# A change to a kernel

A Trainium2 kernel in Tile. Each change is traced through the code before it is run; then its result is given, and at the end why.

## The inputs

The reference program's inputs, by name, type and shape:

~~~text
x: float32 [64, 256, 256]
adj: float32 [64, 256, 256]
L0_gnn_w_se: float32 [3, 256]
L0_gnn_b_se: float32 [3]
L0_gnn_conv1_w: float32 [256, 256, 1]
L0_gnn_bn1_g: float32 [256]
L0_gnn_bn1_b: float32 [256]
L0_gnn_bn1_m: float32 [256]
L0_gnn_bn1_v: float32 [256]
L0_gnn_conv2_w: float32 [256, 256, 17]
L0_gnn_bn2_g: float32 [256]
L0_gnn_bn2_b: float32 [256]
L0_gnn_bn2_m: float32 [256]
L0_gnn_bn2_v: float32 [256]
L0_gnn_w_msg: float32 [256, 256]
L0_gnn_b_msg: float32 [256]
L0_gnn_w_ih: float32 [768, 512]
L0_gnn_b_ih: float32 [768]
L0_gnn_w_hh: float32 [768, 256]
L0_gnn_b_hh: float32 [768]
L1_gnn_W_rel: float32 [256, 256]
L1_gnn_b_rel: float32 [256]
L1_gnn_W_root: float32 [256, 256]
L1_gnn_ln_gamma: float32 [256]
L1_gnn_ln_beta: float32 [256]
~~~

## The kernel

This version passes the check below. Lines that stand in the diff are not repeated here, as marked.

~~~python
import math
from contextlib import ExitStack
import numpy as np
import concourse.bass as bass
import concourse.tile as tile
from concourse import mybir
from concourse.masks import make_identity
from concourse._compat import with_exitstack
F32 = mybir.dt.float32
AF = mybir.ActivationFunctionType
ALU = mybir.AluOpType
P = 128
B, N, D = 64, 256, 256
C = D // P
TAPS, PAD = 17, 8
EPS = 1e-5
R_MSG, R_REL, R_GAMMA, R_BETA, R_IH, R_HH = 0, 256, 512, 768, 1024, 1792
R_ALL = 2560
M, T = 16, 32
BG = 8
NB = B // BG
PI = math.pi
def leaf_angles(phi, m):
# ... lines 24 to 42 stand in the diff
    a = th - PI / 2 if q else th
    return math.tan(a), math.cos(a), q
@with_exitstack
def gnn_two_layers(
    ctx: ExitStack,
    tc: tile.TileContext,
    x: bass.AP,
    adjT: bass.AP,
    w1T: bass.AP,
    w2T: bass.AP,
    wseT: bass.AP,
    wmsgT: bass.AP,
    wihT: bass.AP,
    whhT: bass.AP,
    wrel: bass.AP,
    wroot: bass.AP,
    chan: bass.AP,
    rows: bass.AP,
    bse: bass.AP,
    out: bass.AP,
):
    nc = tc.nc
    const = ctx.enter_context(tc.tile_pool(name="const", bufs=1))
    work = ctx.enter_context(tc.tile_pool(name="work", bufs=2))
    psum = ctx.enter_context(tc.tile_pool(name="psum", bufs=8, space=bass.MemoryType.PSUM))
    def bank(name):
        return psum.tile([P, 512], F32, tag="ps", name=name)
    def stt(o, in0, s, in1, op0=ALU.mult, op1=ALU.add):
        nc.vector.scalar_tensor_tensor(o, in0, s, in1, op0=op0, op1=op1)
    ident = const.tile([P, P], F32)
    make_identity(nc, ident)
    mhalf = const.tile([P, 8], F32)
    nc.vector.memset(mhalf, -0.5)
    ones = const.tile([P, P], F32)
    nc.vector.memset(ones, 1.0)
    tm = tap_matrix()
    tb = np.zeros((2 * TAPS, 2 * NM), np.float32)
    tb[:TAPS, :NM] = tm
    tb[TAPS:, NM:] = tm
    tb_dram = nc.inline_tensor(tb, name="tap_matrix")
    ab = np.zeros((4, 2), np.float32)
    ab[:3, 0] = 1.0
    ab[3, 1] = 1.0
    ab_dram = nc.inline_tensor(ab, name="last_row_one")
    def x_by_tiles(b, q):
        t = work.tile([P, 4, D], F32, tag="xb", name="xb")
        nc.sync.dma_start(
            out=t, in_=x[b * BG:(b + 1) * BG].rearrange("g (t j) d -> (g t) j d", j=M)[:, 4 * q:4 * q + 4, :])
        return t
    def weight(src, k, n, name, eng, at=None):
        t = const.tile([P, k // P, n], F32, name=name) if at is None else at
        eng.dma_start(out=t, in_=src.rearrange("(c p) n -> p c n", p=P))
        return t
    w1 = weight(w1T, D, D, "w1", nc.scalar)
    chan_sb = const.tile([P, 8, C], F32)
    nc.scalar.dma_start(out=chan_sb, in_=chan)
    tap_sb = const.tile([2 * TAPS, 2 * NM], F32)
    nc.scalar.dma_start(out=tap_sb, in_=tb_dram.ap())
    lone = const.tile([4, 2], F32)
    nc.scalar.dma_start(out=lone, in_=ab_dram.ap())
    wms = const.tile([P, C, D + 4], F32)
    nc.vector.memset(wms[:, :, D + 3:], 0.0)
    nc.scalar.dma_start(out=wms[:, :, :D], in_=wmsgT.rearrange("(c p) n -> p c n", p=P))
    nc.scalar.dma_start(out=wms[:, :, D:D + 3], in_=wseT.rearrange("(c p) n -> p c n", p=P))
    bse_row = const.tile([P, 3], F32)
    nc.scalar.dma_start(out=bse_row, in_=bse.rearrange("r o -> o r").to_broadcast([P, 3]))
    bmsg = const.tile([P, D], F32)
    nc.scalar.dma_start(out=bmsg, in_=rows[:, R_MSG:R_MSG + D].to_broadcast([P, D]))
    brel = const.tile([P, D], F32)
    nc.scalar.dma_start(out=brel, in_=rows[:, R_REL:R_REL + D].to_broadcast([P, D]))
    brzn = const.tile([P, 4 * D], F32)
    nc.scalar.dma_start(out=brzn[:, :3 * D], in_=rows[:, R_IH:R_IH + 3 * D].to_broadcast([P, 3 * D]))
    nc.scalar.dma_start(out=brzn[:, 3 * D:], in_=rows[:, R_HH + 2 * D:R_HH + 3 * D].to_broadcast([P, D]))
    bhh = work.tile([P, 2 * D], F32, tag="rz", name="bhh")
    nc.scalar.dma_start(out=bhh, in_=rows[:, R_HH:R_HH + 2 * D].to_broadcast([P, 2 * D]))
    nc.vector.tensor_add(brzn[:, :2 * D], brzn[:, :2 * D], bhh)
    gb = const.tile([P, 2, C], F32)
    nc.scalar.dma_start(out=gb, in_=rows[:, R_GAMMA:R_GAMMA + 2 * D].rearrange("o (v c p) -> p (o v) c", p=P, c=C))
    bn_scale, bn_shift = [], []
    for i in range(2):
        g_, b_, m_, v_ = (chan_sb[:, 4 * i + j, :] for j in range(4))
        sc = const.tile([P, C], F32, name=f"bnsc{i}")
        sh = const.tile([P, C], F32, name=f"bnsh{i}")
        tmp = const.tile([P, C], F32, name=f"bntmp{i}")
        nc.gpsimd.tensor_scalar_add(tmp, v_, EPS)
        nc.gpsimd.tensor_tensor(sc, tmp, mhalf[:, :C], ALU.pow)
        nc.vector.tensor_mul(sc, sc, g_)
        nc.vector.tensor_mul(sh, m_, sc)
        nc.vector.tensor_sub(sh, b_, sh)
        bn_scale.append(sc)
        bn_shift.append(sh)
    bn2_row = const.tile([P, 2, D], F32)
    for i, v in enumerate((bn_scale[1], bn_shift[1])):
        ps = bank("ps_row")
        for c in range(C):
            dg = work.tile([P, P], F32, tag="dg", name="dg", bufs=1)
            nc.vector.tensor_scalar(dg, ident, v[:, c:c + 1], None, ALU.mult)
            nc.tensor.matmul(ps[:, c * P:(c + 1) * P], ones, dg, start=True, stop=True)
# ... lines 141 to 183 stand in the diff
            cs.append(c)
            br, bi = sl(re + k * size + h, h), sl(im + k * size + h, h)
# ... lines 186 to 195 stand in the diff
            while m < n and abs(cs[m] - cs[k]) < 1e-12:
                m += 1
            for base, t in ((re, t_re), (im, t_im)):
                a = halves(base + k * size, m - k, size, False)
# ... lines 200 to 237 stand in the diff
            levels.append([a for p_ in levels[-1] for a in (p_ / 2, p_ / 2 + PI)])
# ... lines 239 to 259 stand in the diff
            for c in range(C):
                ps = bank("ps_xTc")
# ... lines 262 to 267 stand in the diff
                ps = bank("ps_c1")
                for c in range(C):
# ... lines 270 to 366 stand in the diff
                    nc.tensor.transpose(ps[:, j * P:(j + 1) * P], X[:, V + 4 * q + j, o * P:(o + 1) * P], ident)
                pv = ps.rearrange("p (j g t) -> p j g t", j=4, g=BG)
                for h in range(2):
# ... lines 370 to 376 stand in the diff
    whh = weight(whhT, D, 3 * D, "whh", nc.scalar)
    wrr = const.tile([P, C, 2 * D], F32)
    nc.scalar.dma_start(out=wrr[:, :, :D], in_=wrel.rearrange("(c p) n -> p c n", p=P))
# ... lines 380 to 392 stand in the diff
            for n in range(C):
# ... lines 394 to 401 stand in the diff
                nc.tensor.matmul(ps[:, :D + 4], XT[k][:, c, m * P:(m + 1) * P], wms[:, c, :],
                                 start=(c == 0), stop=(c == C - 1))
            nc.vector.tensor_add(st[:, m, 0:3], ps[:, D:D + 3], bse_row)
# ... lines 405 to 430 stand in the diff
        ps = bank("ps_nmp")
        for d in range(C):
            for m in range(C):
# ... lines 434 to 460 stand in the diff
        stt(w, nn, 4.0, w)
        mv = work.tile([P, C, 2], F32, tag="mv", name="mv", bufs=4)
        for n in range(C):
            stats(mv, n, w[:, n, :])
        q = work.tile([P, 2, C], F32, tag="q", name="q", bufs=4)
        nc.gpsimd.tensor_scalar(q[:, 0, :], mv[:, :, 1], 4 * EPS, None, ALU.add)
        nc.gpsimd.tensor_scalar(q[:, 1, :], mv[:, :, 1], 1 + EPS, 4 * EPS * EPS, ALU.mult, ALU.add)
        nc.gpsimd.tensor_tensor(q, q, mhalf[:, :2 * C].rearrange("p (a c) -> p a c", a=2), ALU.pow)
# ... lines 469 to 486 stand in the diff
            for n in range(C):
                q = c * N + n * P
                nc.tensor.transpose(ps[:, q:q + P], H[k][:, n, c * P:(c + 1) * P], ident)
# ... lines 490 to 495 stand in the diff
            ps = bank("ps_out")
            for c in range(C):
# ... lines 498 to 505 stand in the diff
            for m in range(C):
# ... lines 507 to 512 stand in the diff
            stats(mv, n, y[:, n, :])
        q = work.tile([P, C], F32, tag="q3", name="q3", bufs=4)
        sh = work.tile([P, C], F32, tag="sh", name="sh3", bufs=4)
        nc.gpsimd.tensor_scalar(q, mv[:, :, 1], EPS / 4, None, ALU.add)
# ... lines 517 to 580 stand in the diff
           L1_gnn_W_rel, L1_gnn_b_rel, L1_gnn_W_root, L1_gnn_ln_gamma, L1_gnn_ln_beta):
    import concourse.bacc as bacc
    from concourse.bass_utils import run_bass_kernel_spmd
    a = np.asarray
    laid_out = {
        "x": a(x),
        "adjT": a(adj).transpose(0, 2, 1),
        "w1T": a(L0_gnn_conv1_w)[:, :, 0].T,
        "w2T": a(L0_gnn_conv2_w).transpose(1, 2, 0).reshape(C, P, TAPS, D),
        "wseT": a(L0_gnn_w_se).T,
        "wmsgT": a(L0_gnn_w_msg).T,
        "wihT": a(L0_gnn_w_ih).T,
        "whhT": a(L0_gnn_w_hh).T,
        "wrel": a(L1_gnn_W_rel),
        "wroot": a(L1_gnn_W_root),
        "chan": np.stack([a(v).reshape(C, P) for v in (
            L0_gnn_bn1_g, L0_gnn_bn1_b, L0_gnn_bn1_m, L0_gnn_bn1_v,
            L0_gnn_bn2_g, L0_gnn_bn2_b, L0_gnn_bn2_m, L0_gnn_bn2_v)]).transpose(2, 0, 1),
        "rows": np.concatenate([a(v) for v in (
            L0_gnn_b_msg, L1_gnn_b_rel, L1_gnn_ln_gamma, L1_gnn_ln_beta,
            L0_gnn_b_ih, L0_gnn_b_hh)]).reshape(1, R_ALL),
        "bse": a(L0_gnn_b_se).reshape(3, 1),
    }
    nc = bacc.Bacc("TRN2", target_bir_lowering=False, num_devices=1)
    arrays, args = {}, []
    for name, v in laid_out.items():
        v = np.ascontiguousarray(v)
        arrays[f"in_{name}_dram"] = v
        args.append(nc.dram_tensor(f"in_{name}_dram", v.shape, mybir.dt.from_np(v.dtype), kind="ExternalInput").ap())
    args.append(nc.dram_tensor("out_0_dram", (B, N, D), F32, kind="ExternalOutput").ap())
    with tile.TileContext(nc) as tc:
        gnn_two_layers(tc, *args)
    r = run_bass_kernel_spmd(nc, [arrays], core_ids=[0])
    return r.results[0]["out_0_dram"]
~~~

## The check

Each version is built for the chip and then run in the instruction-level simulator with its race detector on. The run must end, and the outputs must be finite and agree with the reference within bounds. A version can fail by a data race, a semaphore race, a deadlock, NaN or inf, wrong values, a read of memory that it has not written, or a refusal by the build. The simulator fills memory that was never written with NaN and refuses most reads of bytes that still belong to an earlier tile. Tile gives a tile its slot at its first write; tiles of one tag take their slots in the order in which the code first writes them, while other ready work may be reordered; a deadlock over slots is found when the kernel is built.

## Change 1, to the kernel above

~~~diff
--- before.py
+++ after.py
@@ -24,19 +24,22 @@
     if m == 1:
         return [phi]
     return leaf_angles(phi / 2, m // 2) + leaf_angles(phi / 2 + PI, m // 2)
-V, U, S, SLOTS = 0, 16, 32, 40
+V, U, S, S2, SLOTS = 0, 16, 32, 40, 48
+HP_LEN = 4 * C * BG * (M + 1)
+PE_WEIGHT = 0.15
+FRONT = 42.0
 LEAVES = [(V + k, V + 8 + k, a) for k, a in enumerate(leaf_angles(PI / 2, 8))]
 LEAVES += [(U + 8 + k, U + 12 + k, a) for k, a in enumerate(leaf_angles(PI / 2, 4))]
 LEAVES += [(U + 4 + k, U + 6 + k, a) for k, a in enumerate(leaf_angles(PI / 2, 2))]
 LEAVES += [(U + 2, U + 3, PI / 2)]
-NM = 3 * len(LEAVES) + 2
+NM = 3 * len(LEAVES) + 3
 def tap_matrix():
     k = np.arange(TAPS)
     cols = []
     for _, _, a in LEAVES:
         c, d = np.cos(k * a) / (T / 2), -np.sin(k * a) / (T / 2)
         cols += [c, d - c, c + d]
-    cols += [np.ones(TAPS) / T, (-1.0) ** k / T]
+    cols += [np.ones(TAPS) / T, (-1.0) ** k / T, np.zeros(TAPS)]
     return np.stack(cols, 1).astype(np.float32)
 def quarter(th):
     q = th >= PI / 2
@@ -141,43 +144,48 @@
         nc.scalar.copy(bn2_row[:, i, :], ps[:, :D])
     w2m = tc.dram_tile([NM, C, P, D], F32, name="w2m")
     def filters():
+        scale = bn2_row[:2 * NM, 0, :].unsqueeze(1).to_broadcast([2 * NM, 2, D])
         for c in range(C):
             for p0 in range(0, P // 2, 8):
                 wt = work.tile([2 * TAPS, 8, D], F32, tag="xc", name="wt", bufs=3)
                 for h in range(2):
                     q = p0 + h * P // 2
-                    nc.sync.dma_start(out=wt[h * TAPS:(h + 1) * TAPS],
-                                      in_=w2T[c, q:q + 8].rearrange("p k o -> k p o"))
+                    src = w2T[c, q:q + 8].rearrange("p k o -> k p o")
+                    nc.sync.dma_start(out=wt[h * TAPS:h * TAPS + 16], in_=src[:16])
+                    nc.sync.dma_start(out=wt[h * TAPS + 16:(h + 1) * TAPS], in_=src[16:])
                 for k in range(0, 8, 4):
                     wo = work.tile([2 * NM, 4, D], F32, tag="rz", name="wo")
                     for j in range(0, 4, 2):
                         ps = bank("ps_w")
                         nc.tensor.matmul(ps[:2 * NM], tap_sb, wt[:, k + j:k + j + 2, :].rearrange("k p o -> k (p o)"),
                                          start=True, stop=True)
-                        nc.vector.tensor_mul(
-                            wo[:, j:j + 2, :], ps[:2 * NM].rearrange("f (p o) -> f p o", p=2),
-                            bn2_row[:2 * NM, 0, :].unsqueeze(1).to_broadcast([2 * NM, 2, D]))
+                        pv, wv = ps[:2 * NM].rearrange("f (p o) -> f p o", p=2), wo[:, j:j + 2, :]
+                        if j == 0:
+                            nc.vector.tensor_mul(wv, pv, scale)
+                        else:
+                            nc.scalar.copy(wv, pv)
+                            nc.gpsimd.tensor_mul(wv, wv, scale)
                     for h in range(2):
                         q = p0 + h * P // 2 + k
-                        nc.scalar.dma_start(out=w2m[:, c, q:q + 4, :], in_=wo[h * NM:(h + 1) * NM])
-                yield
-    X = const.tile([P, SLOTS, D], F32)
-    HP = []
-    for h in range(2):
-        HP.append(const.tile([P, 4, C, BG, M + 1], F32, name=f"hp{h}"))
-        e = 0 if h == 0 else M
-        nc.gpsimd.memset(HP[h][:, :, :, :, e:e + 1], 0.0)
+                        nc.sync.dma_start(out=w2m[:, c, q:q + 4, :], in_=wo[h * NM:(h + 1) * NM])
+                    yield
+    XF = const.tile([P, S2 * D + 2 * HP_LEN], F32)
+    X = XF[:, :SLOTS * D].rearrange("p (s e) -> p s e", e=D)
+    HP = [XF[:, S2 * D + h * HP_LEN:S2 * D + (h + 1) * HP_LEN].rearrange("p (j c g k) -> p j c g k", j=4, c=C, g=BG)
+          for h in range(2)]
     XC = {}
     def sl(a, n, step=1):
         return X[:, a:a + n] if step == 1 else X[:, a:a + (n - 1) * step + 1:step]
+    def cost(n):
+        return 0.15 + 0.265 * n
     def halves(base, n, size, second):
         v = X[:, base:base + n * size].rearrange("p (n s) e -> p n s e", s=size)
         return v[:, :, size // 2:, :] if second else v[:, :, :size // 2, :]
     def temps(a, n, size):
         return X[:, a:a + n * size].rearrange("p (n s) e -> p n s e", s=size)
-    def split(re, im, size, phis):
+    def split(re, im, size, phis, tmp):
         h, n = size // 2, len(phis)
-        t_re, t_im = S, S + n * h
+        t_re, t_im = tmp, tmp + n * h
         cs = []
         for k, phi in enumerate(phis):
             tan, c, turned = quarter(phi / 2)
@@ -186,10 +194,13 @@
             tr, ti = sl(t_re + k * h, h), sl(t_im + k * h, h)
             if turned:
                 stt(tr, br, -tan, bi, op1=ALU.subtract)
+                yield cost(h)
                 stt(ti, bi, -tan, br)
             else:
                 stt(tr, bi, -tan, br)
+                yield cost(h)
                 stt(ti, br, tan, bi)
+            yield cost(h)
         k = 0
         while k < n:
             m = k
@@ -200,38 +211,45 @@
                 b = halves(base + k * size, m - k, size, True)
                 tt = temps(t + k * h, m - k, h)
                 stt(b, tt, -cs[k], a)
+                yield cost((m - k) * h)
                 stt(a, tt, cs[k], a)
+                yield cost((m - k) * h)
             k = m
-    def merge(re, im, size, phis, scales):
+    def merge(re, im, size, phis, scales, tmp, new):
         h, n = size // 2, len(phis)
-        t_re, t_im = S, S + n * h
+        t_re, t_im = tmp, tmp + n * h
         same = all(abs(x0 - x1) < 1e-12 for s0, s1 in scales for x0, x1 in zip(s0, s1))
         for base, t in ((re, t_re), (im, t_im)):
             a, b = halves(base, n, size, False), halves(base, n, size, True)
             tt = temps(t, n, h)
             if same:
                 nc.vector.tensor_sub(tt, a, b)
+                yield cost(n * h)
                 nc.vector.tensor_add(a, a, b)
+                yield cost(n * h)
                 continue
             assert n == 1 and h % 2 == 0
             for j in range(2):
                 rho = scales[0][1][j] / scales[0][0][j]
                 a2, b2 = sl(base + j, h // 2, 2), sl(base + h + j, h // 2, 2)
                 stt(sl(t + j, h // 2, 2), b2, -rho, a2)
+                yield cost(h // 2)
                 stt(a2, b2, rho, a2)
-        new = []
+                yield cost(h // 2)
         for k, phi in enumerate(phis):
             tan, c, turned = quarter(phi / 2)
             hr, hi = sl(re + k * size + h, h), sl(im + k * size + h, h)
             dr, di = sl(t_re + k * h, h), sl(t_im + k * h, h)
             if turned:
                 stt(hr, dr, -tan, di)
+                yield cost(h)
                 stt(hi, di, -tan, dr, op1=ALU.subtract)
             else:
                 stt(hr, di, tan, dr)
+                yield cost(h)
                 stt(hi, dr, -tan, di)
+            yield cost(h)
             new.append(scales[k][0] + [c * s for s in scales[k][0]])
-        return new
     def tree(phi, size):
         levels = [[phi]]
         while size > 2:
@@ -239,21 +257,95 @@
             size //= 2
         return levels
     TREES = [(V, V + 8, 8), (U + 8, U + 12, 4), (U + 4, U + 6, 2)]
-    def split_all(re, im, size):
+    def split_all(re, im, size, tmp):
         for phis in tree(PI / 2, size):
-            split(re, im, size, phis)
+            yield from split(re, im, size, phis, tmp)
             size //= 2
-            yield
-    def merge_all(re, im, size, result):
+    def merge_all(re, im, size, tmp, result):
         levels = tree(PI / 2, size)
         scales = [[1.0] for _ in range(size)]
         s = 2
         for phis in reversed(levels):
-            scales = merge(re, im, s, phis, [(scales[2 * k], scales[2 * k + 1]) for k in range(len(phis))])
+            new = []
+            yield from merge(re, im, s, phis, [(scales[2 * k], scales[2 * k + 1]) for k in range(len(phis))], tmp, new)
+            scales = new
             s *= 2
-            yield
         result.append(scales[0])
+    def butterflies(pairs):
+        for o, a, b, n, add in pairs:
+            (nc.vector.tensor_add if add else nc.vector.tensor_sub)(sl(o, n), sl(a, n), sl(b, n))
+            yield cost(n)
+    def split_u():
+        yield from butterflies([
+            (S2, U, U + 8, 8, True), (U + 8, U, U + 8, 8, False),
+            (U, S2, S2 + 4, 4, True), (U + 4, S2, S2 + 4, 4, False),
+            (S2, U, U + 2, 2, True), (U + 2, U, U + 2, 2, False),
+            (U, S2, S2 + 1, 1, True), (U + 1, S2, S2 + 1, 1, False)])
+        for re, im, size in TREES[:0:-1]:
+            yield from split_all(re, im, size, S2)
+        yield from butterflies([(S2, U + 8, U + 12, 4, True), (S2 + 4, U + 4, U + 6, 2, True),
+                                (S2 + 6, U + 2, U + 3, 1, True)])
+    def load_w(first, n):
+        t = work.tile([P, 3, C, D], F32, tag="w2", name="w2")
+        nc.sync.dma_start(out=t[:, :n], in_=w2m[first:first + n].rearrange("f c p o -> p f c o"))
+        return t
+    def product(ps, slot, w, m):
+        for c in range(C):
+            nc.tensor.matmul(ps, X[:, slot, c * P:(c + 1) * P], w[:, m, c, :], start=(c == 0), stop=(c == C - 1))
+    def products(first, sums):
+        p1, p2, p3 = bank("ps_k1"), bank("ps_k2"), bank("ps_k3")
+        re, im, _ = LEAVES[first]
+        for k in range(2):
+            w = load_w(3 * (first + k), 3)
+            at = slice(k * D, (k + 1) * D)
+            product(p1[:, at], sums + k, w, 0)
+            product(p2[:, at], re + k, w, 1)
+            product(p3[:, at], im + k, w, 2)
+        def take():
+            k1 = sl(sums, 2).rearrange("p s e -> p (s e)")
+            nc.scalar.copy(k1, p1)
+            nc.vector.tensor_sub(sl(re, 2).rearrange("p s e -> p (s e)"), k1, p3)
+            nc.vector.tensor_add(sl(im, 2).rearrange("p s e -> p (s e)"), k1, p2)
+        return take
+    def last_products():
+        w = load_w(3 * 14, 3)
+        wr = load_w(3 * 15, 2)
+        p1, p2, p3 = bank("ps_k1"), bank("ps_k2"), bank("ps_k3")
+        product(p1[:, :D], S2 + 6, w, 0)
+        product(p1[:, D:], U + 2, w, 1)
+        product(p2[:, :D], U + 3, w, 2)
+        product(p3[:, :D], U, wr, 0)
+        product(p3[:, D:], U + 1, wr, 1)
+        def take():
+            nc.scalar.copy(X[:, S2 + 6, :], p1[:, :D])
+            nc.scalar.copy(X[:, U + 1, :], p3[:, D:])
+            nc.vector.tensor_sub(X[:, U + 2, :], X[:, S2 + 6, :], p2[:, :D])
+            nc.vector.tensor_add(X[:, U + 3, :], X[:, S2 + 6, :], p1[:, D:])
+            nc.vector.tensor_add(X[:, U, :], p3[:, :D], bn2_row[:, 1, :])
+        return take
+    def beside(makes, vector, total):
+        spent, take = 0.0, None
+        for i, make in enumerate(makes):
+            new = make()
+            yield PE_WEIGHT * 5.2
+            if take:
+                take()
+                yield 2 * cost(2)
+            take = new
+            while spent < total * (i + 1) / len(makes):
+                t = next(vector, None)
+                if t is None:
+                    break
+                spent += t
+                yield t
+        for t in vector:
+            yield t
+        take()
+        yield 2 * cost(2)
     def conv(b):
+        for h in range(2):
+            e = 0 if h == 0 else M
+            nc.gpsimd.memset(HP[h][:, :, :, :, e:e + 1], 0.0)
         for q in (0, 2, 1, 3):
             xb = x_by_tiles(b, q)
             xTc = work.tile([P, C, 512], F32, tag="xTc", name="xTc", bufs=1)
@@ -262,6 +354,7 @@
                 for j in range(4):
                     nc.tensor.transpose(ps[:, j * P:(j + 1) * P], xb[:, j, c * P:(c + 1) * P], ident)
                 nc.scalar.copy(xTc[:, c, :], ps)
+            yield PE_WEIGHT
             hp = HP[0] if q >= 2 else HP[1]
             at = 1 if q >= 2 else 0
             for o in range(C):
@@ -270,97 +363,40 @@
                     nc.tensor.matmul(ps, w1[:, c, o * P:(o + 1) * P], xTc[:, c, :], start=(c == 0), stop=(c == C - 1))
                 nc.scalar.activation(hp[:, :, o, :, at:at + M], ps.rearrange("p (j g t) -> p j g t", j=4, g=BG),
                                      AF.Relu, bias=bn_shift[0][:, o:o + 1], scale=bn_scale[0][:, o:o + 1])
-            yield
-            r0 = (4 * q + PAD) % M
-            hv = hp.rearrange("p j c g k -> p (j c g) k")
-            for first, op in ((U + r0, ALU.add), (V + r0, ALU.subtract)):
-                nc.vector.tensor_tensor(sl(first, 4).rearrange("p s (r t) -> p (s r) t", t=M),
-                                        hv[:, :, 0:M], hv[:, :, 1:M + 1], op)
-            yield
-        nc.vector.tensor_add(sl(S, 8), sl(U, 8), sl(U + 8, 8))
-        nc.vector.tensor_sub(sl(U + 8, 8), sl(U, 8), sl(U + 8, 8))
-        nc.vector.tensor_add(sl(U, 4), sl(S, 4), sl(S + 4, 4))
-        nc.vector.tensor_sub(sl(U + 4, 4), sl(S, 4), sl(S + 4, 4))
-        yield
-        nc.vector.tensor_add(sl(S, 2), sl(U, 2), sl(U + 2, 2))
-        nc.vector.tensor_sub(sl(U + 2, 2), sl(U, 2), sl(U + 2, 2))
-        nc.vector.tensor_add(sl(U, 1), sl(S, 1), sl(S + 1, 1))
-        nc.vector.tensor_sub(sl(U + 1, 1), sl(S, 1), sl(S + 1, 1))
-        for re, im, size in TREES[::-1]:
-            yield from split_all(re, im, size)
-        nc.vector.tensor_add(sl(S, 8), sl(V, 8), sl(V + 8, 8))
-        yield
-        def load_w(first, n):
-            t = work.tile([P, 3, C, D], F32, tag="w2", name="w2")
-            nc.sync.dma_start(out=t[:, :n], in_=w2m[first:first + n].rearrange("f c p o -> p f c o"))
-            return t
-        def product(ps, slot, w, m):
-            for c in range(C):
-                nc.tensor.matmul(ps, X[:, slot, c * P:(c + 1) * P], w[:, m, c, :], start=(c == 0), stop=(c == C - 1))
-        def products(first, sums):
-            p1, p2, p3 = bank("ps_k1"), bank("ps_k2"), bank("ps_k3")
-            re, im, _ = LEAVES[first]
-            for k in range(2):
-                w = load_w(3 * (first + k), 3)
-                at = slice(k * D, (k + 1) * D)
-                product(p1[:, at], sums + k, w, 0)
-                product(p2[:, at], re + k, w, 1)
-                product(p3[:, at], im + k, w, 2)
-            k1 = sl(sums, 2)
-            nc.scalar.copy(k1.rearrange("p s e -> p (s e)"), p1)
-            nc.vector.tensor_sub(sl(re, 2).rearrange("p s e -> p (s e)"), k1.rearrange("p s e -> p (s e)"), p3)
-            nc.vector.tensor_add(sl(im, 2).rearrange("p s e -> p (s e)"), k1.rearrange("p s e -> p (s e)"), p2)
-        for k in range(0, 8, 2):
-            products(k, S + k)
-            yield
+                yield PE_WEIGHT * 1.7
+            def fold(r0, hp):
+                hv = hp.rearrange("p j c g k -> p (j c g) k")
+                for first, op in ((V + r0, ALU.subtract), (U + r0, ALU.add)):
+                    nc.vector.tensor_tensor(sl(first, 4).rearrange("p s (r t) -> p (s r) t", t=M),
+                                            hv[:, :, 0:M], hv[:, :, 1:M + 1], op)
+                    yield cost(4)
+            yield from fold((4 * q + PAD) % M, hp)
+        yield from split_all(*TREES[0], S)
+        yield from butterflies([(S, V, V + 8, 8, True)])
+        yield from beside([lambda k=k: products(k, S + k) for k in range(0, 8, 2)], split_u(), 22.0)
         scales = []
-        yield from merge_all(*TREES[0], scales)
-        nc.vector.tensor_add(sl(S, 4), sl(U + 8, 4), sl(U + 12, 4))
-        nc.vector.tensor_add(sl(S + 4, 2), sl(U + 4, 2), sl(U + 6, 2))
-        nc.vector.tensor_add(sl(S + 6, 1), sl(U + 2, 1), sl(U + 3, 1))
-        yield
-        for k in range(8, 14, 2):
-            products(k, S + k - 8)
-            yield
-        w = load_w(3 * 14, 3)
-        wr = load_w(3 * 15, 2)
-        p1, p2, p3 = bank("ps_k1"), bank("ps_k2"), bank("ps_k3")
-        product(p1[:, :D], S + 6, w, 0)
-        product(p1[:, D:], U + 2, w, 1)
-        product(p2[:, :D], U + 3, w, 2)
-        product(p3[:, :D], U, wr, 0)
-        product(p3[:, D:], U + 1, wr, 1)
-        nc.scalar.copy(X[:, S + 6, :], p1[:, :D])
-        nc.vector.tensor_sub(X[:, U + 2, :], X[:, S + 6, :], p2[:, :D])
-        nc.vector.tensor_add(X[:, U + 3, :], X[:, S + 6, :], p1[:, D:])
-        nc.vector.tensor_add(X[:, U, :], p3[:, :D], bn2_row[:, 1, :])
-        nc.scalar.copy(X[:, U + 1, :], p3[:, D:])
-        yield
-        yield from merge_all(*TREES[1], scales)
-        yield from merge_all(*TREES[2], scales)
+        yield from beside([lambda k=k: products(k, S2 + k - 8) for k in range(8, 14, 2)] + [last_products],
+                          merge_all(*TREES[0], S, scales), 28.0)
+        yield from merge_all(*TREES[1], S2, scales)
+        yield from merge_all(*TREES[2], S2, scales)
         sv, s8, s4 = scales
-        nc.vector.tensor_add(sl(S, 1), sl(U, 1), sl(U + 1, 1))
-        nc.vector.tensor_sub(sl(S + 1, 1), sl(U, 1), sl(U + 1, 1))
-        nc.vector.tensor_add(sl(U, 2), sl(S, 2), sl(U + 2, 2))
-        nc.vector.tensor_sub(sl(U + 2, 2), sl(S, 2), sl(U + 2, 2))
+        yield from butterflies([(S2, U, U + 1, 1, True), (S2 + 1, U, U + 1, 1, False),
+                                (U, S2, U + 2, 2, True), (U + 2, S2, U + 2, 2, False)])
         for j in range(2):
-            stt(sl(S + j, 2, 2), sl(U + 4 + j, 2, 2), s4[j], sl(U + j, 2, 2))
-            stt(sl(S + 4 + j, 2, 2), sl(U + 4 + j, 2, 2), -s4[j], sl(U + j, 2, 2))
-        yield
+            stt(sl(S2 + j, 2, 2), sl(U + 4 + j, 2, 2), s4[j], sl(U + j, 2, 2))
+            yield cost(2)
+            stt(sl(S2 + 4 + j, 2, 2), sl(U + 4 + j, 2, 2), -s4[j], sl(U + j, 2, 2))
+            yield cost(2)
         for j in range(4):
-            stt(sl(U + j, 2, 4), sl(U + 8 + j, 2, 4), s8[j], sl(S + j, 2, 4))
-            stt(sl(U + 8 + j, 2, 4), sl(U + 8 + j, 2, 4), -s8[j], sl(S + j, 2, 4))
-        yield
+            stt(sl(U + j, 2, 4), sl(U + 8 + j, 2, 4), s8[j], sl(S2 + j, 2, 4))
+            yield cost(2)
+            stt(sl(U + 8 + j, 2, 4), sl(U + 8 + j, 2, 4), -s8[j], sl(S2 + j, 2, 4))
+            yield cost(2)
         for j in range(8):
             stt(sl(V + j, 2, 8), sl(V + j, 2, 8), sv[j], sl(U + j, 2, 8))
-            if j % 4 == 3:
-                yield
-        for q in (0, 2, 1, 3):
-            xb = x_by_tiles(b, q)
-            nc.vector.tensor_add(sl(V + 4 * q, 4), sl(V + 4 * q, 4), xb)
-        yield
+            yield cost(2)
         xcs = [work.tile([P, C, 4, N], F32, tag="xc", name="xc", bufs=3) for _ in range(2)]
-        for q in range(4):
+        def channels(q):
             for o in range(C):
                 ps = bank("ps_xc")
                 for j in range(4):
@@ -370,7 +406,16 @@
                     nc.scalar.activation(
                         xcs[h][:, o].rearrange("p g (t j) -> p j g t", j=M)[:, 4 * q:4 * q + 4],
                         pv[:, :, 4 * h:4 * h + 4, :], AF.Relu)
-            yield
+                yield 1.0
+        before = None
+        for q in range(4):
+            xb = x_by_tiles(b, q)
+            nc.vector.tensor_add(sl(V + 4 * q, 4), sl(V + 4 * q, 4), xb)
+            yield cost(4)
+            if before:
+                yield from before
+            before = channels(q)
+        yield from before
         for g in range(BG):
             XC[b * BG + g] = (xcs[g // 4], g % 4)
     wih = weight(wihT, 2 * D, 3 * D, "wih", nc.scalar)
@@ -380,13 +425,15 @@
     nc.scalar.dma_start(out=wrr[:, :, D:], in_=wroot.rearrange("(c p) n -> p c n", p=P))
     nc.gpsimd.tensor_scalar(wrr, wrr, 0.5, None, ALU.mult)
     nc.gpsimd.tensor_scalar(brel, brel, 0.5, None, ALU.mult)
-    XG, ADJ, XT, NMP, AT, MSG, X1, H = {}, {}, {}, {}, {}, {}, {}, {}
+    XG, ADJ, XT, NMP, AT, MSG, X1, H, ST, RZ, OUTS = ({} for _ in range(11))
     def load(k):
+        if k >= B:
+            return
         XG[k] = work.tile([P, C, D], F32, tag="x", name="x", bufs=3)
         nc.sync.dma_start(out=XG[k], in_=x[k].rearrange("(c p) d -> p c d", p=P))
         ADJ[k] = work.tile([P, C, N], F32, tag="adj", name="adj", bufs=4)
         nc.sync.dma_start(out=ADJ[k], in_=adjT[k].rearrange("(c p) n -> p c n", p=P))
-    def messages(k):
+    def transposes(k):
         XT[k] = work.tile([P, C, N], F32, tag="xT", name="xT", bufs=3)
         ps = bank("ps_xT")
         for c in range(C):
@@ -394,8 +441,9 @@
                 q = c * N + n * P
                 nc.tensor.transpose(ps[:, q:q + P], XG[k][:, n, c * P:(c + 1) * P], ident)
         nc.scalar.copy(XT[k].rearrange("p c n -> p (c n)"), ps)
+    def messages(k):
         MSG[k] = work.tile([P, C, D], F32, tag="msg", name="msg")
-        st = work.tile([P, C, 4], F32, tag="st", name="st")
+        st = work.tile([P, C, 4], F32, tag="st", name="st", bufs=3)
         for m in range(C):
             ps = bank("ps_msg")
             for c in range(C):
@@ -405,26 +453,31 @@
             nc.vector.tensor_add(MSG[k][:, m, :], ps[:, :D], bmsg)
         nc.scalar.activation(MSG[k], MSG[k], AF.Relu)
         sq = work.tile([P, C, 3], F32, tag="sq", name="sq")
-        ns = work.tile([P, C], F32, tag="ns", name="ns")
+        ns = work.tile([P, C], F32, tag="ns", name="ns", bufs=3)
         nc.gpsimd.tensor_mul(sq, st[:, :, 0:3], st[:, :, 0:3])
         nc.gpsimd.tensor_add(ns, sq[:, :, 0], sq[:, :, 1])
         nc.gpsimd.tensor_add(ns, ns, sq[:, :, 2])
         nc.gpsimd.tensor_scalar(st[:, :, 3], ns, -0.5, None, ALU.mult)
         nc.gpsimd.tensor_scalar(ns, ns, -1.0, None, ALU.mult)
-        return st, ns
-    def distances(k, st, ns):
+        ST[k] = (st, ns)
+    def factors(k):
+        st, ns = ST[k]
         ps = bank("ps_sT")
         for m in range(C):
             nc.tensor.transpose(ps[:4, m * P:(m + 1) * P], st[:, m, :], ident)
         lr = work.tile([4, 2, N], F32, tag="lr", name="lr", bufs=1)
         nc.scalar.activation(lr[:, 0, :], ps[:4, :N], AF.Identity, bias=lone[:, 1:2], scale=lone[:, 0:1])
         nc.vector.tensor_copy(lr[:, 1, :], ps[:4, :N])
+        ST[k] = (lr, ns)
+    def distances(k):
+        lr, ns = ST[k]
         AT[k] = work.tile([P, C, N], F32, tag="AT", name="AT")
         ps = bank("ps_dist")
         for m in range(C):
             nc.tensor.matmul(ps[:, m * N:(m + 1) * N], lr[:, 0, m * P:(m + 1) * P], lr[:, 1, :], start=True, stop=True)
         for m in range(C):
             nc.scalar.activation(AT[k][:, m, :], ps[:, m * N:(m + 1) * N], AF.Exp, bias=ns[:, m:m + 1], scale=2.0)
+    def mask(k):
         nc.vector.tensor_mul(AT[k], AT[k], ADJ[k])
     def passing(k):
         NMP[k] = work.tile([P, C, N], F32, tag="nmp", name="nmp")
@@ -434,27 +487,42 @@
                 nc.tensor.matmul(ps[:, d * N:(d + 1) * N], MSG[k][:, m, d * P:(d + 1) * P], AT[k][:, m, :],
                                  start=(m == 0), stop=(m == C - 1))
         nc.scalar.copy(NMP[k].rearrange("p c n -> p (c n)"), ps)
-    def gates(k, n, rz, gn):
+    def inputs(k, n):
         xc, g = XC[k]
         q = slice(n * P, (n + 1) * P)
-        ins = [xc[:, 0, g, q], xc[:, 1, g, q], NMP[k][:, 0, q], NMP[k][:, 1, q]]
-        prz, pn = bank("ps_rz"), bank("ps_n")
+        return q, [NMP[k][:, 0, q], NMP[k][:, 1, q], xc[:, 0, g, q], xc[:, 1, g, q]], (2, 3, 0, 1)
+    def gates_rz(k, n):
+        if n == 0:
+            RZ[k] = (work.tile([P, C, 2 * D], F32, tag="rz", name="rz"),
+                     work.tile([P, C, 2 * D], F32, tag="gn", name="gn"))
+        q, ins, order = inputs(k, n)
+        prz = bank("ps_rz")
         for c in range(C):
             nc.tensor.matmul(prz, XT[k][:, c, q], whh[:, c, 0:2 * D], start=(c == 0), stop=False)
-        for i, t in enumerate(ins):
-            nc.tensor.matmul(prz, t, wih[:, i, 0:2 * D], start=False, stop=(i == 3))
+        for i, t in zip(order, ins):
+            nc.tensor.matmul(prz, t, wih[:, i, 0:2 * D], start=False, stop=(i == 1))
+        rz = RZ[k][0]
+        nc.vector.tensor_add(rz[:, n, :], prz, brzn[:, :2 * D])
+        nc.scalar.activation(rz[:, n, :], rz[:, n, :], AF.Tanh, scale=0.5)
+    def gates_n(k, n):
+        q, ins, order = inputs(k, n)
+        pn = bank("ps_n")
         for c in range(C):
             nc.tensor.matmul(pn[:, D:], XT[k][:, c, q], whh[:, c, 2 * D:], start=(c == 0), stop=(c == C - 1))
-        for i, t in enumerate(ins):
-            nc.tensor.matmul(pn[:, :D], t, wih[:, i, 2 * D:], start=(i == 0), stop=(i == 3))
-        nc.vector.tensor_add(rz[:, n, :], prz, brzn[:, :2 * D])
-        nc.scalar.activation(rz[:, n, :], rz[:, n, :], AF.Tanh, scale=0.5)
-        nc.vector.tensor_add(gn[:, n, :], pn, brzn[:, 2 * D:])
-    def update(k, rz, gn):
+        for j, (i, t) in enumerate(zip(order, ins)):
+            nc.tensor.matmul(pn[:, :D], t, wih[:, i, 2 * D:], start=(j == 0), stop=(j == 3))
+        nc.vector.tensor_add(RZ[k][1][:, n, :], pn, brzn[:, 2 * D:])
+    def stats(mv, k, src):
+        st = work.tile([P, 6], F32, tag="bst", name="bst", bufs=4)
+        nc.vector.bn_stats(st, src)
+        nc.vector.bn_aggr(mv[:, k, :], st)
+    def update(k):
+        rz, gn = RZ[k]
         nn = work.tile([P, C, D], F32, tag="nn", name="nn", bufs=1)
         stt(nn, rz[:, :, :D], 1.0, gn[:, :, D:], op0=ALU.add, op1=ALU.mult)
         stt(nn, nn, 0.5, gn[:, :, :D])
         nc.scalar.activation(nn, nn, AF.Tanh)
+        yield
         w = work.tile([P, C, D], F32, tag="w", name="w", bufs=1)
         nc.vector.tensor_sub(w, XG[k], nn)
         stt(w, rz[:, :, D:], 3.0, w, op0=ALU.add, op1=ALU.mult)
@@ -469,18 +537,16 @@
         sh = work.tile([P, C], F32, tag="sh", name="sh", bufs=4)
         nc.gpsimd.tensor_mul(sh, mv[:, :, 0], q[:, 0, :])
         nc.gpsimd.tensor_scalar(sh, sh, -1.0, None, ALU.mult)
-        H[k] = work.tile([P, C, D], F32, tag="h", name="h")
-        X1[k] = work.tile([P, C, D], F32, tag="x1", name="x1", bufs=3)
+        yield
+        H[k] = work.tile([P, C, D], F32, tag="h", name="h", bufs=1)
+        X1[k] = work.tile([P, C, D], F32, tag="x1", name="x1", bufs=2)
         for n in range(C):
             nc.vector.tensor_scalar(H[k][:, n, :], w[:, n, :], mv[:, n, 0:1], q[:, 1, n:n + 1],
                                     ALU.subtract, ALU.mult)
         for n in range(C):
             nc.scalar.activation(X1[k][:, n, :], w[:, n, :], AF.Identity, bias=sh[:, n:n + 1], scale=q[:, 0, n:n + 1])
-    def stats(mv, k, src):
-        st = work.tile([P, 6], F32, tag="bst", name="bst", bufs=4)
-        nc.vector.bn_stats(st, src)
-        nc.vector.bn_aggr(mv[:, k, :], st)
-    def project(k):
+        yield
+    def transposes_h(k):
         hT = work.tile([P, C, N], F32, tag="hT", name="hT", bufs=1)
         ps = bank("ps_hT")
         for c in range(C):
@@ -490,6 +556,9 @@
         for c in range(C):
             nc.scalar.activation(hT[:, c, :], ps[:, c * N:(c + 1) * N], AF.Identity,
                                  bias=gb[:, 1, c:c + 1], scale=gb[:, 0, c:c + 1])
+        H[k] = hT
+    def project(k):
+        hT = H[k]
         hr = work.tile([P, C, D], F32, tag="hr", name="hr", bufs=1)
         outs = []
         for n in range(C):
@@ -498,8 +567,9 @@
                 nc.tensor.matmul(ps, hT[:, c, n * P:(n + 1) * P], wrr[:, c, :], start=(c == 0), stop=(c == C - 1))
             nc.scalar.copy(hr[:, n, :], ps[:, :D])
             outs.append(ps)
-        return hr, outs
-    def aggregate(k, hr, outs):
+        OUTS[k] = (hr, outs)
+    def aggregate(k):
+        hr, outs = OUTS[k]
         y = work.tile([P, C, D], F32, tag="y", name="y")
         for n in range(C):
             po = outs[n][:, D:]
@@ -507,6 +577,7 @@
                 nc.tensor.matmul(po, ADJ[k][:, m, n * P:(n + 1) * P], hr[:, m, :], start=False, stop=(m == C - 1),
                                  skip_group_check=True)
             nc.vector.tensor_add(y[:, n, :], po, brel)
+        yield
         stt(y, y, 0.0, X1[k], op0=ALU.max, op1=ALU.add)
         mv = work.tile([P, C, 2], F32, tag="mv", name="mv3", bufs=4)
         for n in range(C):
@@ -517,64 +588,101 @@
         nc.gpsimd.tensor_tensor(q, q, mhalf[:, :C], ALU.pow)
         nc.gpsimd.tensor_mul(sh, mv[:, :, 0], q)
         nc.gpsimd.tensor_scalar(sh, sh, -1.0, None, ALU.mult)
+        yield
         for n in range(C):
             nc.scalar.activation(y[:, n, :], y[:, n, :], AF.Identity, bias=sh[:, n:n + 1], scale=q[:, n:n + 1])
         nc.scalar.dma_start(out=out[k].rearrange("(c p) d -> p c d", p=P), in_=y)
-    first = conv(0)
-    fl = filters()
-    for i in range(8):
-        next(first)
-        next(fl, None)
-        next(fl, None)
-    for _ in fl:
-        pass
-    load(0)
-    load(1)
-    pre = messages(0)
-    for _ in first:
-        pass
-    distances(0, *pre)
-    passing(0)
-    n_steps = 0
-    for b in range(NB):
-        coming = conv(b + 1) if b + 1 < NB else iter(())
-        done, steps, points = 0, 60, 4 * BG - 3
-        at = 0
-        def pump():
-            nonlocal done, at
-            at += 1
-            while done < steps * at / points:
-                if next(coming, "end") == "end":
-                    done = 10 ** 9
-                    break
-                done += 1
-        for i in range(BG):
-            k = b * BG + i
-            if k + 2 < B:
+        yield
+    def step(g):
+        if g is not None:
+            next(g, None)
+    with tc.manual_schedule(engines={mybir.EngineType.PE, mybir.EngineType.DVE, mybir.EngineType.Activation,
+                             mybir.EngineType.Pool, mybir.EngineType.SP}):
+        first, total = conv(0), 0.0
+        fl = filters()
+        for i in range(32):
+            next(fl)
+            while total < FRONT * (i + 1) / 32:
+                total += next(first)
+        for _ in fl:
+            pass
+        load(0)
+        load(1)
+        early = [lambda: transposes(0), lambda: messages(0), lambda: transposes(1), lambda: messages(1),
+                 lambda: factors(0), lambda: distances(0), lambda: mask(0), lambda: passing(0)]
+        mark = total
+        for t in first:
+            total += t
+            if early and total > mark + 6.0:
+                mark = total
+                early.pop(0)()
+        for f in early:
+            f()
+        POINTS = 10
+        y_left = None
+        for b in range(NB):
+            coming = conv(b + 1) if b + 1 < NB else iter(())
+            done, at, goal = 0.0, 0, BG * POINTS - 4
+            def pump():
+                nonlocal done, at
+                at += 1
+                while done < total * at / goal:
+                    t = next(coming, None)
+                    if t is None:
+                        done = 1e9
+                    else:
+                        done += t
+            for k in range(b * BG, (b + 1) * BG):
                 load(k + 2)
-            rz = work.tile([P, C, 2 * D], F32, tag="rz", name="rz")
-            gn = work.tile([P, C, 2 * D], F32, tag="gn", name="gn")
-            gates(k, 0, rz, gn)
-            pump()
-            if k + 1 < B:
-                pre = messages(k + 1)
-            gates(k, 1, rz, gn)
-            if k + 1 < B:
-                distances(k + 1, *pre)
-            pump()
-            if k > 0:
-                res = project(k - 1)
-            pump()
-            if k + 1 < B:
-                passing(k + 1)
-            update(k, rz, gn)
-            if k > 0:
-                aggregate(k - 1, *res)
-            pump()
-        for _ in coming:
-            pass
-    res = project(B - 1)
-    aggregate(B - 1, *res)
+                up = update(k)
+                agg = None
+                gates_rz(k, 0)
+                pump()
+                if k + 1 < B:
+                    factors(k + 1)
+                gates_n(k, 0)
+                pump()
+                step(y_left)
+                if k > 0:
+                    transposes_h(k - 1)
+                if k + 1 < B:
+                    distances(k + 1)
+                pump()
+                gates_rz(k, 1)
+                if k + 1 < B:
+                    mask(k + 1)
+                pump()
+                gates_n(k, 1)
+                pump()
+                if k > 0:
+                    project(k - 1)
+                step(up)
+                pump()
+                if k + 2 < B:
+                    transposes(k + 2)
+                step(up)
+                pump()
+                if k + 1 < B:
+                    passing(k + 1)
+                pump()
+                if k > 0:
+                    agg = aggregate(k - 1)
+                step(agg)
+                step(up)
+                pump()
+                if k + 2 < B:
+                    messages(k + 2)
+                step(agg)
+                pump()
+                y_left = agg
+            for _ in coming:
+                pass
+        step(y_left)
+        transposes_h(B - 1)
+        project(B - 1)
+        agg = aggregate(B - 1)
+        for _ in range(3):
+            step(agg)
 def kernel(x, adj, L0_gnn_w_se, L0_gnn_b_se, L0_gnn_conv1_w, L0_gnn_bn1_g, L0_gnn_bn1_b, L0_gnn_bn1_m,
            L0_gnn_bn1_v, L0_gnn_conv2_w, L0_gnn_bn2_g, L0_gnn_bn2_b, L0_gnn_bn2_m, L0_gnn_bn2_v,
            L0_gnn_w_msg, L0_gnn_b_msg, L0_gnn_w_ih, L0_gnn_b_ih, L0_gnn_w_hh, L0_gnn_b_hh,
~~~

### Trace

1. The hunks in the diff's order.
- Constants: S2=40, SLOTS=48, HP_LEN, FRONT, and NM=48 with a zero column.
- `filters`: two loads per `wt`, tag "rz" `wo`, half the scaling on Activation and Pool, stores on SP, a yield per `k`.
- `XF` holds both X and HP.
- `split`, `merge`: `tmp` argument, costs yielded.
- `split_u`, `products`, `last_products`, `beside`: three PSUM banks per product, `take` deferred.
- `conv`: HP memset per batch, new order.
- Image stages cut up; h bufs 1, x1 bufs 2, st and ns bufs 3.
- Main loop: `tc.manual_schedule`, FRONT interleave, ten pumps per image.

2. Does space grow? `XF` is `S2 * D + 2 * HP_LEN` = 10240+2176 = 12416 floats, the old X (10240) plus both HP. X takes 48*256 = 12288, inside it. So slots 40 to 47 alias HP, and h and x1 shrink. No growth.

3. Does the alias damage HP? S2 is first written in `split_u`, after all four folds of that batch. The next `conv` starts with `nc.gpsimd.memset(HP[h][:, :, :, :, e:e + 1], 0.0)`, and the activations rewrite the other 16 columns. These are views of one tile, so Tile orders them. Closed.

4. Filter shapes: 2*NM = 96 partitions, `wt` rows 0..15, 16, 17..32, 33, all loaded. Pool multiplies `wv` by `scale`, both in SBUF, so the Trainium skill's PSUM page, which bars Pool from PSUM, is respected. Columns 42..44 and 45..46 are what `last_products` loads. Yields: 2*8*2 = 32, matching `range(32)`.

5. Is `w2m` complete before `load_w`? Cost per `q` in `conv`: 0.15+0.51+2*1.21 = 3.08, four give 12.32. The V splits: size 8 is 6*1.21 = 7.26; size 4 is 4*0.68+4*1.21 = 7.56; size 2 is 8*0.415+8*0.68 = 8.76. Sum 35.90. The butterfly of 8 adds 2.27, giving 38.17. The next call enters `beside` and runs `products(0, S)`.
The loop allows `FRONT * (i + 1) / 32`: i=27 gives 36.75, above 35.90, so the butterfly runs; i=29 gives 39.375, above 38.17, so `products(0, S)` is written after only 30 filter chunks. Chunks 31 and 32 (c=1, p 56..63 and 120..127) are not yet stored. `load_w` reads every c and p of its filters, so it reads unwritten DRAM, filled with NaN. A later store cannot be a dependency of an earlier read. This is a real fault, seen once the kernel runs.

6. PSUM slots: 8 in tag "ps". In `beside`, `new = make()` then `yield PE_WEIGHT * 5.2` then `take()` of the previous one. At that yield two products hold 6 banks, with the older `take` not yet written. `project` holds two more in `outs` until `aggregate`. If a pump stops at that yield between `project` and `aggregate`, all 8 are held. Does it happen?

7. Totals of `conv`. `beside` one: `split_u` costs 9.15+10.95+2.305 = 22.405, plus 4*0.78 and 4*1.36, ending at 69.135. `beside` two: `merge_all` for V is 8.16+7.56+7.86 = 23.58, ending at 101.275. The two small merges add 8.46+2.49, giving 112.225. Then 2.19+2.72+5.44+5.44 gives 128.015, and the channels 4*1.21+8 give 140.855. A pump is 140.855/76 = 1.8534.

8. Ends of the second and later makes, with the interval in pumps:
- 45.48: (24.12, 24.54].
- 53.095: (28.23, 28.65].
- 60.56: (32.26, 32.68].
- 78.025: (41.68, 42.10], holding 42.
- 87.195: (46.63, 47.05], holding 47.
- 96.135: (51.45, 51.87].
Check of the fifth: `beside` two starts at 69.135; make 0 gives 69.915; vector work to 7.33 gives 77.245; make 1 gives 78.025; take 79.385; vector work to 14.36 gives 86.415; make 2 gives 87.195. Pump 47 aims at 87.108, above 86.415, so it calls `make` and stops on its yield.

9. Pump 42 is the second pump of the fifth image: no `outs` is live then (aggregate of the previous image is past its adds), so six banks plus one at a time fit. Pump 47 is the seventh pump of that image: it follows `transposes(k + 2)` and precedes `passing(k + 1)`. Held banks: three of make 1, three of make 2, two `outs` from `project(k - 1)`. That is 8 of 8.

10. Can `passing` get a bank? Its matmuls are the next on PE. The `outs` are released by `nc.vector.tensor_add(y[:, n, :], po, brel)`, which needs the aggregate matmuls, behind `passing` on PE. Make 1's banks are released by its `take`, whose first line is `nc.scalar.copy(k1, p1)`; on Activation it stands behind `nc.scalar.copy(NMP[k]...)`, which needs `passing`. Its subtraction on DVE needs that copy, and its add releasing p2 needs k1 as well. The Trainium skill's PSUM page calls the ScalarE and VectorE queues strict FIFO, and says matmuls start in program order. `tc.manual_schedule` names PE, DVE and Activation, so by its name the written order is kept. The cycle PE → slot → Activation → PE closes, and no slot becomes free.

11. Other places: `st`, `ns` with three slots cover `messages(k + 2)`. `h` with one slot is read by `transposes_h(k - 1)` before `update(k)` writes the next. `x1` with two covers k-1 and k. These hold.

12. Forecast: two faults. The NaN read needs a run; the slot cycle at pump 47 of batch 0 is met while the kernel is built, so it comes first. If the schedule could move the `take` copy ahead, the NaN from the unfinished `w2m` would remain. Deadlock is expected, with NaN next.

Verdict before the run: it deadlocks (chance of passing: 4 in 100).

### Result

The version deadlocked.

~~~text
DeadlockException: Deadlock detected!
Tile adj_2191 (needed by I-2192, InstDMACopy from kernel.py::435) is waiting for a slot of tag 'adj' (without tag= or offset=, a tile's tag is its name) of pool 'work' (bufs=4); all of that tag's slots are held by adj_1338, adj_1516, adj_1751, adj_1970.
Tile ps_nmp_2126 (needed by I-2127, InstMatmult from kernel.py::487) is waiting for a slot of tag 'ps' of pool 'psum' (bufs=8); all of that tag's slots are held by ps_k1_2003, ps_k1_2106, ps_k2_2004, ps_k2_2107, ps_k3_2005, ps_k3_2108, ps_out_2066, ps_out_2070.
If the tiles on a line above must be live at the same time, raise bufs= for their tag or give some of them another tag.
  line 719, in kernel: with tile.TileContext(nc) as tc:
~~~

## Trying a fix

Steps 9 and 10 found it: ps_nmp_2126 (line 487) waits while ps_k1_2003/2106, ps_k2_2004/2107, ps_k3_2005/2108 and ps_out_2066/2070 hold all 8 slots. `beside` must write `take` before `make`. Step 5's unfinished `w2m` needs a smaller `FRONT`.

~~~diff
--- before.py
+++ after.py
@@ -28,5 +28,5 @@
 HP_LEN = 4 * C * BG * (M + 1)
 PE_WEIGHT = 0.15
-FRONT = 42.0
+FRONT = 35.0
 LEAVES = [(V + k, V + 8 + k, a) for k, a in enumerate(leaf_angles(PI / 2, 8))]
 LEAVES += [(U + 8 + k, U + 12 + k, a) for k, a in enumerate(leaf_angles(PI / 2, 4))]
@@ -327,10 +327,9 @@
         spent, take = 0.0, None
         for i, make in enumerate(makes):
-            new = make()
-            yield PE_WEIGHT * 5.2
             if take:
                 take()
                 yield 2 * cost(2)
-            take = new
+            take = make()
+            yield PE_WEIGHT * 5.2
             while spent < total * (i + 1) / len(makes):
                 t = next(vector, None)
~~~

At any yield `beside` now holds three banks; with two `outs` and one short-lived bank that is six of 8. Each `take` still follows its vector work, and the cost total is unchanged. With `FRONT` 35.0, below 38.17, every filter store is written before the first `load_w`. The remaining risk is a fault hidden behind the deadlock, such as a race under the manual schedule; the other slot counts look sufficient, so passing is likely. Chance of passing: 84 in 100.

The patched version passed the check.

The run confirms that the patched version passes in the simulator; it was not run on a chip. Three banks is the most that `beside` now holds at a yield; at the yield after a `take()` it holds none. The patch cures both faults for the check, but no run tested the `FRONT` hunk alone. It gives up writing a product ahead of the older `take()`, and some interleaving of `conv(0)` with the filters. Another place to mend is `project` and `aggregate`, whose `outs` stay open across pumps.

## Why change 1 failed

Where the written order is kept, all slots of `ps` must not be held by tiles whose release is written after the next `ps` tile's first write and needs that write, directly or through work that it stands behind on an engine. This follows from the reported holders and the written order. Before the change, `products` wrote its copy, subtraction and addition with no yield after its matmuls.

A read of `w2m` must be written after every store that it needs. Before, the eight interleaved steps of `conv(0)` stopped short of the first `load_w`.

On a chip. The build stops while the instructions are being ordered, so no program exists and nothing reaches a chip.

The trace in hindsight. Steps 7 to 10 decided the deadlock and hold. Step 1 miscounts one thing on which nothing rests: each `wt` is filled by four loads, two per half, not two.

Step 10 took from its name that `tc.manual_schedule` keeps the written order; the first result supports it.

Step 5's second fault follows from the code, but no run showed it. In the patched version the last trip aims at 35.0 and the total stops at 35.22, short of the 38.17 after which the first product is written, so all 32 chunks precede it.

To carry over. When a change defers PSUM evacuation across a generator's yield under a manually fixed order, count the banks held at each place where the caller can stop, including those the caller itself keeps open. Where all slots of the tag are held, check that a release of one is written before the next tile of that tag is first written. Check also that every store is written before the read that needs it.
